# A change to a kernel

A Trainium2 kernel in raw Bass for eight cores. Each change is traced through the code before it is run; then its result is given, and at the end why.

## The inputs

The reference program's inputs, by name, type and shape, before any split over the cores:

~~~text
x: float32 [8, 512, 512]
condB_theta: float32 [8]
condB_phi: float32 [8]
itok_B_34_63: int32 [8]
fside_Bx16xSxS_0: float32 [8, 16, 512, 512]
itok_B_0_15: int32 [8]
condB_dt: float32 [8]
mask_Bx1xSxS_bk0: bool [8, 1, 512, 512]
L1_cond_W_ada: float32 [512, 1024]
L1_cond_b_ada: float32 [1024]
L1_cond_Wq: float32 [512, 512]
L1_cond_bq: float32 [512]
L1_cond_Wk: float32 [512, 512]
L1_cond_bk: float32 [512]
L1_cond_Wv: float32 [512, 512]
L1_cond_bv: float32 [512]
L1_cond_Wo: float32 [512, 512]
L1_cond_bo: float32 [512]
L1_cond_W1: float32 [512, 2048]
L1_cond_b1: float32 [2048]
L1_cond_W2: float32 [2048, 512]
L1_cond_b2: float32 [512]
L1_cond_g2: float32 [512]
L1_cond_beta2: float32 [512]
L2_cond_down_W: float32 [128, 512]
L2_cond_down_b: float32 [128]
L2_cond_up_W: float32 [512, 128]
L2_cond_up_b: float32 [512]
L2_cond_expert_W: float32 [16, 128, 128]
L2_cond_expert_b: float32 [16, 128]
L2_cond_domain_emb: float32 [16, 128]
L2_cond_ln_gamma: float32 [512]
L2_cond_ln_beta: float32 [512]
L3_cond_A_grid: float32 [2, 512, 512]
L3_cond_B_grid: float32 [3, 512, 512]
~~~

## The kernel

This version passes the check below. Parts that the changes do not touch are left out, as marked.

~~~python
import math
from contextlib import ExitStack
import concourse.bass as bass
import concourse.mybir as mybir
from concourse.alu_op_type import AluOpType as ALU
ACT = mybir.ActivationFunctionType
F32 = mybir.dt.float32
F32R = mybir.dt.float32r
BF16 = mybir.dt.bfloat16
I32 = mybir.dt.int32
U8 = mybir.dt.uint8
P = 128
S = 512
D = 512
T = S // P
DT = D // P
HEADS = 16
DH = D // HEADS
GH = P // DH
GROUPS = HEADS // GH
# ... lines 21 to 23 left out
FT = FF // P
QUARTERS = 4
FQ = FT // QUARTERS
# ... lines 27 to 51 left out
EDGE_OWN, EDGE_OTHER = [3.5, -4.5, 2.5, -0.5], [0.5, -1.5, 1.5, -0.5]
LAST = T - 1
W = D + 2
EDGE_ROWS = 2 * LAST
ORDER = (0, LAST, 1, 2)
ENDS = (1, LAST, 2, 0)
JOB_X, JOB_Q0, JOB_K0 = 0, T, T + 1
JOB_V = T + 4
# ... lines 60 to 65 left out
SLOTS = 5
RING = SLOTS * GH
SCORE_BANKS = 3
# ... lines 69 to 73 left out
def slot_project(g, which):
    if g == 1:
        return range(which - 1, which)
    first = g * T * GH - 23 + 7 * which
    return range(first, first + 4)
# ... lines 79 to 81 left out
    if stage == 0:
        return slot_taken(GROUPS - 1, 1) + 1 + (len(OUTPUT_GROUPS[0]) + 1) * j + j // 3
    return (OUTPUT_GROUPS[stage][-1] + 1) * T * GH + 2 + GH * j
# ... lines 85 to 91 stand in the diff
    return JOB_QK + 2 * (g - 2) if g >= 2 else JOB_Q0 + 2 * g
def job_k(g):
    return job_q(g) + 1
def by_rows(array):
    return array.rearrange("(p t) d -> p t d", t=T)
def identity(nc, pool, padded, ident, zeroed):
    nc.gpsimd.memset(padded[:, :], 0.0).then_inc(zeroed, 1)
    pool.wait_ge(zeroed, 1)
    return nc.gpsimd.affine_select(out=ident[:, :], in_=ident[:, :], compare_op=ALU.not_equal, fill=1.0,
# ... lines 101 to 104 left out
class Shared:
    def __init__(self, nc, ctx):
        def sb(name, shape, dt=F32):
            return ctx.enter_context(nc.sbuf_tensor(name, shape, dt))
        def sem(name):
            return ctx.enter_context(nc.semaphore(name))
        self.padded = sb("padded", [P, P + 2 * PAD])
        self.ident = self.padded[:, PAD:PAD + P]
        self.weights = sb("weights", [P, QUARTERS, 2 * DT * D], F32R)
        self.x1 = sb("x1", [P, T, D])
        self.raw = sb("raw", [P, DT, D])
        self.columns = sb("columns", [P, COLUMNS])
        self.ints = self.columns[:, COL_INTS:COL_INTS + 2].bitcast(I32)
        self.scalars = self.columns[:, COL_SCALARS:COL_SCALARS + 3]
# ... lines 119 to 125 left out
        self.banks = [ctx.enter_context(nc.psum_tensor(f"shared{i}", [P, 512], F32)) for i in range(SCORE_BANKS)]
    def slot(self, n, part, tiles=DT):
        size = DT * D
# ... lines 129 to 135 stand in the diff
            return at.enter_context(nc.sbuf_tensor("at_" + name, shape, dt))
        def sem(name):
            return ctx.enter_context(nc.semaphore("at_" + name))
        def bank(name):
            return ctx.enter_context(nc.psum_tensor("at_" + name, [P, 512], F32))
        ident, x1, raw = shared.ident, shared.x1, shared.raw
        stats, moments, rstd = shared.stats, shared.moments, shared.rstd
        wv, wq, wk, xt = ([shared.slot(n, part) for part in range(2)] for n in (SLOT_V, SLOT_QW, SLOT_KW, SLOT_X))
        bq_raw, bk = (shared.columns[:, c:c + GROUPS] for c in (COL_BQ, COL_BK))
# ... lines 145 to 155 stand in the diff
        q_stack, k_stack = [s[0] for s in stacks], [s[1] for s in stacks]
        rows = sb("rows", [P, 4, D])
        bv, bo, g2, beta2 = (rows[:, n, :] for n in (ROW_BV, ROW_BO, ROW_G2, ROW_BETA2))
        wo = sb("wo", [P, DT, D])
        masked_add, ident_bf = sb("masked_add", [P, T, S], BF16), sb("ident_bf", [P, P], BF16)
        bq = sb("bq", [P, GROUPS])
        cond_cols = sb("cond_cols", [P, 2 * DT])
        angle, turns, waves = (sb(n, [P, 2, 4]) for n in ("angle", "turns", "waves"))
        unused = sb("unused", [P, 1])
        step_x, silu = sb("step_x", [P, 2]), sb("silu", [P, DT])
        v_sb = sb("v_sb", [P, T, D])
        later_q, later_k = ([sb(f"{n}_{part}", [P, S], F32R)[:, :] for part in ("hi", "lo")] for n in "qk")
        with ExitStack() as early:
            first_q, first_k = ([sb(f"first_{n}_{part}", [P, S], F32R, at=early)[:, :] for part in ("hi", "lo")] for n in "qk")
        ctx_t = sb("ctx_t", [P, GROUPS, S])
# ... lines 171 to 174 left out
        probs = sb("probs", [P, RING, S])
# ... lines 176 to 182 left out
        ps_s = shared.banks
        ps_p = [bank(f"ps_p{i}") for i in range(2)]
        ps_x = [bank(f"ps_x{i}") for i in range(2)]
# ... lines 186 to 192 stand in the diff
        raw_in = [sem(f"raw_in{i}") for i in range(3)]
# ... lines 194 to 200 stand in the diff
        unshifted_made, values_rounded = sem("unshifted_made"), sem("values_rounded")
        mask_made, bias_masked = sem("mask_made"), sem("bias_masked")
        rounded, weights_rounded = sem("rounded"), sem("weights_rounded")
        queries_split, keys_split, values_split = sem("queries_split"), sem("keys_split"), sem("values_split")
        stacked = [[sem(f"{n}_stacked{i}") for n in "qk"] for i in range(2)]
        job_filled, job_taken = sem("job_filled"), sem("job_taken")
# ... lines 207 to 209 left out
        recip_made, recip_ready, recip_spread, recip_copied = sem("recip_made"), sem("recip_ready"), sem("recip_spread"), sem("recip_copied")
        ctx_ready, ctx_taken = sem("ctx_ready"), sem("ctx_taken")
        hid_scaled, divisor_made, hid_taken = sem("hid_scaled"), sem("divisor_made"), sem("hid_taken")
# ... lines 213 to 224 stand in the diff
            engine.dma_start(probs[:, slot * GH:(slot + 1) * GH, :],
                             bias_tiles[g * GH:(g + 1) * GH, t].rearrange("h p k -> p h k")).then_inc(bias_landed[slot], 16)
        def bias_seen(engine, s):
            engine.wait_ge(bias_landed[s % SLOTS], 16 * (s // SLOTS + 1))
        def job_bank(n):
            if n < JOB_Q0:
                return (ps_m, ps_s[2], ps_s[1], ps_s[0])[n]
            if n >= JOB_O[0]:
                return (ps_m, ps_p[0], ps_m, ps_p[1], ps_x[0], ps_p[0], ps_m, ps_x[1])[n - JOB_O[0]]
            if n in (JOB_K0 + 1, JOB_K0 + 2):
                return ps_x[JOB_K0 + 2 - n]
            if n >= JOB_QK or n % 2 == 0:
                return ps_m
            return ps_x[1] if n > JOB_K0 else ps_x[0]
        def in_shape(bank, out):
            return bank[:, :] if len(out.shape) == 2 else bank[:, :].rearrange("p (t n) -> p t n", t=T)
# ... lines 241 to 247 left out
        def stack(engine, g, which, heads):
            parts, out, order = ((q_parts(g), q_stack, (0, 0, 1)), (k_parts(g), k_stack, (0, 1, 0)))[which]
            job = (job_q, job_k)[which](g)
            engine.wait_ge(job_taken, job + 1)
            if g >= 2:
                engine.wait_ge(scores_ready, (g - 1) * T * GH)
            for head in heads:
                for row, part in enumerate(order):
                    engine.dma_start(out[g % 2][row * DH:(row + 1) * DH, head, :].bitcast(F32),
                                     parts[part][head * DH:(head + 1) * DH, :].bitcast(F32)).then_inc(stacked[g % 2][which], 16)
        with nc.Block() as block:
            @block.sync
            def _(sp):
                sp.dma_start(shared.columns[:, :], a["columns"]).then_inc(trig_in, 16)
                sp.dma_start(ada_row[:, :], a["L1_cond_b_ada"].rearrange("(o n) -> o n", o=1)).then_inc(row_in, 16)
                for i in range(2):
                    sp.dma_start(x1[:, i * HX:(i + 1) * HX, :], by_rows(a["x"])[:, i * HX:(i + 1) * HX, :]).then_inc(x_in[i], 16)
                for i in range(DT):
                    sp.dma_start(w_ada[:, i, :], a["L1_cond_W_ada"][i * P:(i + 1) * P]).then_inc(ada_in[i], 16)
# ... lines 267 to 272 left out
                def load_w1(q):
                    if q:
                        sp.wait_ge(shared.w1_split, DT * q)
                    sp.dma_start(raw[:, :, :], a["L1_cond_W1"][:, q * D:(q + 1) * D].rearrange("(t p) n -> p t n", p=P)).then_inc(shared.w1_in, 16)
                for s in range(STEPS):
                    if s < SLOTS:
                        load_bias(sp, s)
                    else:
                        sp.wait_ge(probs_turned, GH * (s - SLOTS) + GH)
                    if s == 0:
                        sp.dma_start(rows[:, ROW_BV:ROW_BO + 1, :], a["attention_rows"][ROW_BV:ROW_BO + 1].partition_broadcast(P)).then_inc(rows_in, 16)
# ... lines 284 to 292 stand in the diff
                sp.wait_ge(shared.w1_split, DT * QUARTERS)
                sp.dma_start(raw[:, :, :], a["L1_cond_W2"][0:D].rearrange("(t p) n -> p t n", p=P)).then_inc(shared.w2_in[0], 16)
            @block.gpsimd
            def _(pool):
                g_ = nc.gpsimd
                identity(nc, pool, shared.padded, ident, zeroed).then_inc(shared.ident_made, 1)
                g_.memset(shared.power[:, :], -0.5).then_inc(shared.ident_made, 1)
                g_.memset(shared.eps[:, :], EPS).then_inc(shared.ident_made, 1)
                def inverse_deviation(n):
                    t = n % T
                    pool.wait_ge(stats_made, 2 * n + 2)
                    g_.tensor_tensor(rstd[:, t:t + 1], moments[:, t, 1:2], shared.eps[:, :], ALU.add).then_inc(rstd_chain, 1)
                    pool.wait_ge(rstd_chain, n + 1)
                    g_.tensor_tensor(rstd[:, t:t + 1], rstd[:, t:t + 1], shared.power[:, :], ALU.pow).then_inc(rstd_made, 1)
                def masked(u):
# ... lines 308 to 310 left out
                    g_.tensor_tensor(tile, tile, masked_add[:, s % T, :], ALU.add).then_inc(bias_masked, 1)
# ... lines 312 to 319 left out
                for t in range(T):
                    pool.wait_ge(residual_scaled, t + 1)
                    g_.tensor_tensor(x1[:, t, :], x1[:, t, :], bo, ALU.add).then_inc(residual_made, 1)
# ... lines 323 to 331 left out
            def _(dve):
# ... lines 333 to 338 left out
                v.memset(ones[:, :], 1.0).then_inc(ones_made, 1)
# ... lines 340 to 342 left out
                for c in range(2):
                    v.tensor_scalar(angle[:, c, 0:HT], shared.columns[:, COL_FREQ:COL_FREQ + HT], step_x[:, 1:2], None,
                                    ALU.mult).then_inc(chain, 1)
# ... lines 346 to 348 left out
                for c in range(2):
                    then(v.tensor_scalar(turns[:, c, :], angle[:, c, :], 1 / (2 * math.pi), 0.25 * c, ALU.mult, ALU.add))
                then(v.tensor_scalar(turns[:, :, :], turns[:, :, :], ROUND, None, ALU.add))
                then(v.tensor_scalar(turns[:, :, :], turns[:, :, :], ROUND, None, ALU.subtract))
                for part in (TWO_PI_A, TWO_PI_B, TWO_PI_C):
                    then(v.scalar_tensor_tensor(angle[:, :, :], turns[:, :, :], -part, angle[:, :, :], ALU.mult, ALU.add))
                then(v.tensor_scalar(angle[:, 1, :], angle[:, 1, :], math.pi / 2, None, ALU.add))
                v.tensor_scalar(angle[:, :, :], angle[:, :, :], PI_IN, -PI_IN, ALU.min, ALU.max).then_inc(waved, 1)
                then(v.tensor_scalar(bq[:, :], bq_raw, DH ** -0.5, None, ALU.mult))
                dve.wait_ge(row_in, 16)
                v.tensor_scalar(ada_row[:, 0:D], ada_row[:, 0:D], 1.0, None, ALU.add).then_inc(ones_made, 1)
                dve.wait_ge(shared.ident_made, 3)
                v.tensor_copy(ident_bf[:, :], ident[:, :]).then_inc(consts, 1)
# ... lines 362 to 368 stand in the diff
                        v.scalar_tensor_tensor(second, second, cos, rot[:, 1, c, half, :], ALU.mult, ALU.subtract).then_inc(rotated, 1)
                def take_stats(i):
                    for t in range(i * HX, (i + 1) * HX):
                        dve.wait_ge(rotated, 4 * i + 4)
                        v.bn_stats(stats[:, t, :], x1[:, t, :]).then_inc(stats_made, 1)
                        dve.wait_ge(stats_made, 2 * t + 1)
                        v.bn_aggr(moments[:, t, :], stats[:, t, :]).then_inc(stats_made, 1)
                def standardise(i):
                    for t in range(i * HX, (i + 1) * HX):
                        dve.wait_ge(rstd_made, t + 1)
                        v.tensor_scalar(x1[:, t, :], x1[:, t, :], moments[:, t, 0:1], rstd[:, t:t + 1],
                                        ALU.subtract, ALU.mult).then_inc(x_ready, 1)
                rotate(0)
                take_stats(0)
                rotate(1)
# ... lines 384 to 396 stand in the diff
                    if bias is None:
                        v.tensor_tensor(lo, source, hi.bitcast(F32), ALU.subtract).then_inc(hid_taken if job in JOB_H else job_taken, 1)
                    else:
                        v.scalar_tensor_tensor(lo, source, bias, hi.bitcast(F32), ALU.add, ALU.subtract).then_inc(job_taken, 1)
                def rest_q(g):
                    take_rest(job_q(g), T + 2 * g + 1, q_parts(g)[1], q_parts(g)[0], bq[:, g:g + 1])
                def rest_k(g):
# ... lines 404 to 409 stand in the diff
                                           xt[0][:, t, :].bitcast(F32), ALU.mult, ALU.subtract).then_inc(unshifted_made, 1)
                    dve.wait_ge(unshifted_made, t + 1)
                    v.tensor_scalar(xt[1][:, t, :], unshifted[:, t, :], cond_cols[:, DT + t:DT + t + 1], None, ALU.add).then_inc(job_taken, 1)
                dve.wait_ge(weights_rounded, QUERIES_ROUNDED)
# ... lines 414 to 421 stand in the diff
                    if t == 0:
                        dve.wait_ge(rows_in, 16)
                    dve.wait_ge(job_filled, JOB_V + t + 1)
                    v.tensor_tensor(v_sb[:, t, :], job_bank(JOB_V + t)[:, :], bv, ALU.add).then_inc(job_taken, 1)
                def bias_and_max(u):
                    s, head = u // GH, u % GH
                    dve.wait_ge(scores_ready, u + 1)
                    if u in ON_POOL:
                        dve.wait_ge(bias_masked, ON_POOL.index(u) + 1)
# ... lines 431 to 433 left out
                    v.tensor_tensor_reduce(tile, ps_s[u % SCORE_BANKS][:, :], tile, -1.0, 3.0e38, ALU.add, ALU.min,
# ... lines 435 to 442 left out
                def spoil(s):
                    dve.wait_ge(scores_biased, GH * (s + 1))
                    v.tensor_scalar(spoilt[s % 2][:, :], neg_max[s % 2][:, :], 1.0e10, 0.0, ALU.mult, ALU.mult).then_inc(recip_made, 1)
# ... lines 446 to 450 left out
                def join_spoilt(s):
                    dve.wait_ge(recip_made, 2 * s + 2)
                    v.tensor_tensor(recip[s % 2][:, :], recip[s % 2][:, :], spoilt[s % 2][:, :], ALU.add).then_inc(recip_ready, 1)
                def take_ctx(s):
                    g, t = s // T, s % T
                    dve.wait_ge(recip_copied, s + 1)
                    v.tensor_tensor(ctx_t[:, g, t * P:(t + 1) * P], ps_ctx[s % 2], recip_b[s % 2][:, :],
                                    ALU.mult).then_inc(ctx_taken, 1)
                def round_w1(q, t):
                    if t == 0:
                        last = (JOB_V + T - 1, job_q(GROUPS - 1), job_k(GROUPS - 1), job_k(GROUPS - 1))[q]
                        dve.wait_ge(job_filled, last + 1)
                        dve.wait_ge(shared.w1_in, 16 * q + 16)
                    v.tensor_copy(shared.slot(q, 0)[:, t, :], raw[:, t, :]).then_inc(shared.w1_rounded, 1)
                def new_x1_a(stage, j):
# ... lines 466 to 468 left out
                    else:
                        dve.wait_ge(job_taken, n - T + 1)
                    dve.wait_ge(job_filled, n + 1)
                    v.tensor_tensor(x1[:, j, :], job_bank(n)[:, :], x1[:, j, :], ALU.add).then_inc(job_taken, 1)
                def new_x1(j):
                    dve.wait_ge(job_taken, JOB_OA + T * (EARLY_STAGES - 1) + j + 1)
                    dve.wait_ge(job_filled, JOB_O[j] + 1)
                    v.tensor_tensor(x1[:, j, :], job_bank(JOB_O[j])[:, :], x1[:, j, :], ALU.add).then_inc(job_taken, 1)
                    dve.wait_ge(job_taken, JOB_O[j] + 1)
                    v.bn_stats(stats[:, j, :], x1[:, j, :]).then_inc(stats_made, 1)
                    dve.wait_ge(stats_made, 2 * (T + j) + 1)
                    v.bn_aggr(moments[:, j, :], stats[:, j, :]).then_inc(stats_made, 1)
                def scale_normal(j):
# ... lines 482 to 485 left out
                    v.scalar_tensor_tensor(normed[j], x1[:, j, :], moments[:, j, 0:1], g2,
                                           ALU.subtract, ALU.mult).then_inc(hid_scaled, 1)
                def rest_h(j):
                    take_rest(JOB_H[j], T + 2 * GROUPS + j + 1, columns_of(h[1], j), columns_of(h[0], j))
                last_steps = UNITS + TAKE + 2
# ... lines 491 to 498 stand in the diff
                    if t % GH == 0 and 1 <= step <= STEPS:
                        join_spoilt(step - 1)
# ... lines 501 to 513 left out
                    for q, at in enumerate(W1_AT):
                        if 0 <= t - at - 1 < DT and q not in W1_ON_POOL:
# ... lines 516 to 536 left out
            def _(act):
                def round_job(job, out, bias=0.0):
                    if job in JOB_H:
                        act.wait_ge(hid_filled, JOB_H.index(job) + 1)
                    else:
                        act.wait_ge(job_filled, job + 1)
                    source = in_shape(job_bank(job), out)
                    nc.scalar.activation(out, source, ACT.Identity, bias=bias).then_inc(rounded, 1)
# ... lines 545 to 558 left out
                def take_turned(u):
# ... lines 560 to 563 left out
                    nc.scalar.copy(probs_t[s % 2][:, head, :, :].rearrange("p t k -> p (t k)"),
                                   ps_p[u % 2][:, :]).then_inc(turned_taken[u % 2], 1)
                def copy_recip(s):
# ... lines 567 to 569 left out
                    nc.scalar.copy(recip_b[s % 2][:, :], ps_recip[s % 2]).then_inc(recip_copied, 1)
                act.wait_ge(ones_made, 1)
                nc.scalar.activation(unused[0:1, :], ones[:, 0:1], ACT.Sin)
                act.wait_ge(waved, 1)
                nc.scalar.activation(waves[:, :, :], angle[:, :, :], ACT.Sin).then_inc(waved, 1)
                def turn_x(i):
                    half = slice(i * HX, (i + 1) * HX)
# ... lines 577 to 588 stand in the diff
                    nc.scalar.activation(w[0], source, ACT.Identity, scale=scale).then_inc(weights_rounded, 1)
                def round_x(t):
# ... lines 591 to 600 stand in the diff
                act.wait_ge(mask_landed, 16)
                nc.scalar.activation(masked_add[:, :, :], mask_in[:, :, :], ACT.Identity, scale=MASKED).then_inc(mask_made, 1)
                nc.scalar.activation(unused[:, :], shared.power[:, :], ACT.Exp)
# ... lines 604 to 606 left out
                for t in range(UNITS + TAKE):
# ... lines 608 to 610 left out
                        if t == slot_taken(g, 1):
                            round_k(g)
                    if 0 <= t - TAKE < UNITS and (t - TAKE) % GH not in DVE_HEADS:
# ... lines 614 to 621 stand in the diff
                    if t >= CONTEXT and (t - CONTEXT) % GH == 0:
                        copy_recip((t - CONTEXT) // GH)
                for s in range((UNITS + TAKE - CONTEXT - 1) // GH + 1, STEPS - 1):
                    copy_recip(s)
                def make_divisor(j):
# ... lines 627 to 629 left out
                    nc.scalar.activation(divisors[j], ident[:, :], ACT.Identity, scale=rstd[:, j:j + 1]).then_inc(divisor_made, 1)
# ... lines 631 to 638 left out
            def _(pe):
                def bank_free(n):
                    before = [k for k in range(n) if job_bank(k) is job_bank(n)]
                    if before:
                        pe.wait_ge(job_taken, before[-1] + 1)
# ... lines 644 to 647 left out
                def job(n, products, first=0, last=None):
                    last = len(products) if last is None else last
                    if first == 0:
                        bank_free(n)
                    for k in range(first, last):
                        lhs, rhs = products[k]
                        product = nc.tensor.matmul(job_bank(n)[:, :], lhs, rhs, start=(k == 0), stop=(k == len(products) - 1))
                    if last == len(products):
                        product.then_inc(job_filled, 1)
# ... lines 657 to 663 left out
                def turn_tile(n, source):
                    bank_free(n)
                    for t in range(DT):
                        last = nc.tensor.transpose(job_bank(n)[:, t * P:(t + 1) * P], source[:, t * P:(t + 1) * P], ident[:, :])
                    last.then_inc(job_filled, 1)
                def scores(u):
                    s, head = u // GH, u % GH
                    g, t = s // T, s % T
                    if u == 0:
                        pe.wait_ge(mask_made, 1)
                        pe.wait_ge(consts, 1)
                        pe.wait_ge(job_taken, JOB_K0 + 1)
# ... lines 676 to 694 left out
                def turn(u):
                    pe.wait_ge(probs_ready, u + 1)
                    if u < 2:
                        pe.wait_ge(residual_scaled, T)
                    if u >= 2:
                        pe.wait_ge(turned_taken[u % 2], u // 2)
                    for t in range(T):
                        last = nc.tensor.transpose(ps_p[u % 2][:, t * P:(t + 1) * P],
                                                   probs[:, u % RING, t * P:(t + 1) * P], ident[:, :])
                    last.then_inc(probs_turned, 1)
                def context(s):
                    g = s // T
                    if s < 2:
                        pe.wait_ge(job_taken, JOB_V + T)
# ... lines 709 to 712 left out
                    for t in range(T):
                        for head in range(GH):
                            col = g * P + head * DH
                            last = nc.tensor.matmul(ps_ctx[s % 2][head * DH:(head + 1) * DH, :], v_sb[:, t, col:col + DH],
                                                    probs_t[s % 2][:, head, t, :], start=(t == 0), stop=(t == T - 1))
                    last.then_inc(ctx_ready, 1)
                def spread(s):
                    pe.wait_ge(recip_ready, s + 1)
                    for head in range(GH):
                        last = nc.tensor.matmul(ps_recip[s % 2][head * DH:(head + 1) * DH, :],
                                                recip[s % 2][:, head:head + 1].to_broadcast([P, DH]), ident[:, :],
                                                start=True, stop=True)
                    last.then_inc(recip_spread, 1)
                def turn_normed(j):
# ... lines 727 to 730 left out
                    for last, source, matrix in ((False, beta2, ident[:, :]), (True, normed[j], divisors[j])):
# ... lines 732 to 734 left out
                        for t in range(DT):
                            product = nc.tensor.matmul(job_bank(n)[:, t * P:(t + 1) * P], source[:, t * P:(t + 1) * P], matrix,
                                                       start=not last and t == 0, stop=last and t == DT - 1)
# ... lines 738 to 747 left out
                def keep_warm(count):
                    for _ in range(count):
                        nc.tensor.matmul(ps_ctx[0], ident[:, :], ident[:, :], start=True, stop=True)
                pe.wait_ge(shared.ident_made, 3)
                keep_warm(WARM_UP[0])
                def cond_rows(lhs, rhs, start=False, stop=False):
# ... lines 754 to 777 stand in the diff
                        if j == T - 1:
                            turned.then_inc(job_filled, 1)
                keep_warm(WARM_UP[-1])
                for which, landed in ((1, KEYS_ROUNDED), (0, QUERIES_ROUNDED)):
# ... lines 782 to 785 left out
                    for t in range(DT):
                        pe.wait_ge(job_taken, JOB_X + t + 1)
# ... lines 788 to 825 left out
EXPERTS_AT = (FQ - 1, FQ, 2 * FQ - 1, 2 * FQ)
FED = SCORE_BANKS
FIRST_TOKENS, LAST_TOKENS = slice(0, S // 2), slice(S // 2, S)
def feed(nc, shared, h, i, tokens):
# ... lines 830 to 832 left out
    for k, (lhs, rhs) in enumerate(pairs):
        last = nc.tensor.matmul(shared.banks[i % SCORE_BANKS][:, tokens], lhs, rhs, start=(k == 0 and tokens.start == 0),
                                stop=(k == len(pairs) - 1 and tokens.stop == S))
    return last
def feed_forward(nc, a, shared, h, out_dram):
    with ExitStack() as ctx:
        def sb(name, shape, dt=F32, at=ctx):
            return at.enter_context(nc.sbuf_tensor("ff_" + name, shape, dt))
        def sem(name):
            return ctx.enter_context(nc.semaphore("ff_" + name))
        def bank(name):
            return ctx.enter_context(nc.psum_tensor("ff_" + name, [P, 512], F32))
        ident, x1, raw, columns = shared.ident, shared.x1, shared.raw, shared.columns
# ... lines 846 to 869 left out
        LOWER = 32
# ... lines 871 to 891 left out
        row_chain, rows_made, cols_made, edge_chain = sem("row_chain"), sem("rows_made"), sem("cols_made"), sem("edge_chain")
# ... lines 893 to 905 left out
        with nc.Block() as block:
            @block.sync
            def _(sp):
                def load_w2(n, out):
                    sp.dma_start(out[:, :, :], a["L1_cond_W2"][n * D:(n + 1) * D].rearrange("(t p) n -> p t n", p=P)).then_inc(shared.w2_in[n % 2], 16)
# ... lines 911 to 933 left out
                def load_edge(n, edge, row):
                    first = edge * LOWER + 2 * n
                    sp.dma_start(edge_rows[first:first + 2, :], by_row[row:row + 1, ORDER[n], :, :]).then_inc(edge_in, 16)
                for n in range(LAST):
                    sp.wait_ge(rows_made, 2 * n + 2)
# ... lines 939 to 941 left out
                for n, t in enumerate(ENDS):
                    sp.wait_ge(out_ready, n + 1)
                    sp.dma_start(by_rows(out_dram)[:, t, :], x1[:, t, :]).then_inc(stored, 16)
                sp.wait_ge(stored, 16 * T)
            @block.gpsimd
            def _(pool):
                g_ = nc.gpsimd
                pool.wait_ge(rows_in, 16)
                for n, t in enumerate(ORDER):
                    pool.wait_ge(turned, n + 1)
                    g_.tensor_tensor(x1[:, t, :], x1[:, t, :], up_b, ALU.add).then_inc(x2_biased, 1)
                    if n == LAST:
                        pool.wait_ge(rows_made, 2 * LAST)
                        g_.tensor_tensor(neighbours[:, :], dn(t - 1), up(t + 1), ALU.add).then_inc(neighbours_made, 1)
                    pool.wait_ge(stats_made, 2 * n + 2)
                    g_.tensor_tensor(rstd[:, t:t + 1], moments[:, t, 1:2], shared.eps[:, :], ALU.add).then_inc(rstd_chain, 1)
# ... lines 958 to 965 left out
                    for u in range(2):
                        g_.tensor_tensor(cols[:, u, 1:D + 1], by_col[:, t, u, :], x1[:, t, :], ALU.mult).then_inc(cols_made, 1)
                    pool.wait_ge(centred, n + 1)
                    g_.tensor_tensor(centre[:, t, :], centre[:, t, :], x1[:, t, :], ALU.mult).then_inc(centre_made, 1)
                pool.wait_ge(centre_made, CENTRES[LAST] - 1)
                pool.wait_ge(neighbours_made, 1)
                g_.tensor_tensor(centre[:, t, :], centre[:, t, :], neighbours[:, :], ALU.add).then_inc(centre_made, 1)
            @block.vector
            def _(dve):
# ... lines 975 to 997 left out
                def rest_w2(n, half, split):
                    dve.wait_ge(w2_rounded, n + 1)
                    tiles = slice(half * FQ // 2, (half + 1) * FQ // 2)
                    v.tensor_tensor(shared.slot(n, 1)[:, tiles], (raw, raw2)[n % 2][:, tiles, :], shared.slot(n, 0)[:, tiles].bitcast(F32),
                                    ALU.subtract).then_inc(split, 1)
# ... lines 1003 to 1006 left out
                def downwards(grids, before):
                    dve.wait_ge(grid_chain, before)
                    v.scalar_tensor_tensor(grids[:, :, 1, :], grids[:, :, 1, :], 2.0, grids[:, :, 0, :],
                                           ALU.mult, ALU.subtract).then_inc(grid_chain, 1)
                for i in range(FT):
# ... lines 1012 to 1020 left out
                    if i in EXPERTS_AT:
                        first = EXPERTS_AT.index(i) * FQ
# ... lines 1023 to 1036 left out
                def add(out, first, second):
# ... lines 1038 to 1068 left out
                def row_fields(n):
# ... lines 1070 to 1073 left out
                    v.scalar_tensor_tensor(q[:, 1:D + 1], mix_grid[:, :], quarter_dt[:, 0:1], f, ALU.mult, ALU.mult).then_inc(row_chain, 1)
                    for field_of in (dn, up):
                        v.scalar_tensor_tensor(field_of(t), field_of(t), half_dt[:, 0:1], f, ALU.mult, ALU.mult).then_inc(row_chain, 1)
                    dve.wait_ge(row_chain, before + 1)
                    v.tensor_tensor(q[:, 0:W:D + 1], q[:, 1:D + 1:D - 1], q[:, 2:D:D - 3], ALU.subtract).then_inc(row_chain, 1)
                    dve.wait_ge(row_chain, before + 4)
                    v.scalar_tensor_tensor(q[:, 0:W:D + 1], q[:, 0:W:D + 1], 3.0, q[:, 3:D - 1:D - 5], ALU.mult, ALU.add).then_inc(row_chain, 1)
                    dve.wait_ge(row_chain, before + 5)
                    v.tensor_tensor(last_slope if n == LAST else slope[:, :], q[:, 2:W], q[:, 0:D], ALU.subtract).then_inc(row_chain, 1)
# ... lines 1083 to 1085 left out
                    v.scalar_tensor_tensor(dn(t), slope[:, :], -1.0, dn(t), ALU.mult, ALU.add).then_inc(rows_made, 1)
                    add(up(t), slope[:, :], up(t)).then_inc(rows_made, 1)
                def edge_columns(n):
                    dve.wait_ge(cols_made, 2 * n + 2)
                    for c, (out, first) in enumerate(((0, 1), (D + 1, D + 1 - T))):
                        v.tensor_tensor(col_p[:, c, :, :], cols[:, :, first:first + T],
                                        edges[:, c, :].rearrange("p (a k) -> p a k", a=2), ALU.mult).then_inc(edge_chain, 1)
                    for c, out in enumerate((0, D + 1)):
                        dve.wait_ge(edge_chain, 4 * n + c + 1)
                        v.tensor_reduce(cols[:, 1 - c, out:out + 1], col_p[:, c, :, :], mybir.AxisListType.XY, ALU.add).then_inc(edge_chain, 1)
                def add_columns(n, u, signal):
# ... lines 1097 to 1103 left out
                    v.scalar_tensor_tensor(c, neighbours_of, half_dt[:, 0:1], c, ALU.mult, ALU.add).then_inc(signal, 1)
# ... lines 1105 to 1122 left out
            def _(act):
                def round_w2(n):
                    act.wait_ge(ff_filled, FQ * (n + 1))
                    act.wait_ge(shared.w2_in[n % 2], 16 * (n // 2 + 1))
                    nc.scalar.copy(shared.slot(n, 0), (raw, raw2)[n % 2][:, :, :]).then_inc(w2_rounded, 1)
                for i in range(FT):
# ... lines 1129 to 1131 left out
                    for out in (act32[:, i % 2, :], acts[0][:, i, :]):
                        nc.scalar.activation(out, ps_f[i % 3][:, :], ACT.Gelu_apprx_sigmoid,
                                             bias=columns[:, COL_B1 + i:COL_B1 + i + 1]).then_inc(gelu_made, 1)
# ... lines 1135 to 1138 left out
                for n, t in enumerate(ORDER):
                    act.wait_ge(turned, n + 1)
                    nc.scalar.copy(x2t[:, :, :].rearrange("p t n -> p (t n)"), ps_t[:, :]).then_inc(x2t_taken, 1)
                    act.wait_ge(down_done, n + 1)
                    nc.scalar.activation(low[:, :], ps_d[:, 0:P], ACT.Gelu,
                                         bias=columns[:, COL_DOWN_B:COL_DOWN_B + 1]).then_inc(low_made, 1)
                    act.wait_ge(mix_done, n + 1)
                    nc.scalar.activation(mixed[:, :], ps_d[:, P:2 * P], ACT.Identity, bias=shift[:, 0:1]).then_inc(mixed_made, 1)
                    act.wait_ge(grids_made, 2)
                    nc.scalar.activation(centre[:, t, :], centre[:, t, :], ACT.Identity, scale=minus_half_dt[:, 0:1], bias=1.0).then_inc(centred, 1)
                    act.wait_ge(f_made, n + 1)
                    nc.scalar.copy(x1[:, t, :], ps_u[:, :]).then_inc(f_copied, 1)
                act.wait_ge(up_done, T)
                for n, diagonal in enumerate(slope_diagonals):
                    weight = columns[:, COL_EDGE + 4 + n:COL_EDGE + 5 + n]
                    nc.scalar.activation(diagonal, ident[:, :], ACT.Identity, scale=weight).then_inc(slope_diagonals_made, 1)
                for t in ENDS:
# ... lines 1156 to 1164 left out
                    nc.scalar.activation(x1[:, t, :], tile, ACT.Relu).then_inc(out_ready, 1)
            @block.tensor
            def _(pe):
                for i in range(FT):
# ... lines 1169 to 1172 left out
                    last = feed(nc, shared, h, i, LAST_TOKENS if i < FED else slice(0, S))
                    last.then_inc(ff_filled, 1)
                def turn_x2(n):
# ... lines 1176 to 1178 left out
                    for k in range(DT):
                        last = nc.tensor.transpose(ps_t[:, k * P:(k + 1) * P], x1[:, ORDER[n], k * P:(k + 1) * P], ident[:, :])
                    last.then_inc(turned, 1)
                def down(n):
# ... lines 1183 to 1185 left out
                    for k in range(DT):
                        last = nc.tensor.matmul(ps_d[:, 0:P], down_t[:, k, :], x2t[:, k, :], start=(k == 0), stop=(k == DT - 1))
                    last.then_inc(down_done, 1)
# ... lines 1189 to 1199 left out
                for n, t in enumerate(ORDER):
                    if n >= 2:
                        pe.wait_ge(x2_made, n - 1)
                    for i in range(FT):
# ... lines 1204 to 1211 left out
                        for k, (lhs, rhs) in enumerate(three([acts[k][:, i, t * P:(t + 1) * P] for k in range(2)],
                                                             [w2[i // FQ][k][:, i % FQ, :] for k in range(2)])):
                            last = nc.tensor.matmul(acc[n % 2][:, :], lhs, rhs, start=(i == 0 and k == 0), stop=(i == FT - 1 and k == 2))
                    last.then_inc(acc_filled, 1)
                def add_to(out, matrix, rows_of, start=False, stop=False):
                    return nc.tensor.matmul(out[:, :], matrix, rows_of, start=start, stop=stop)
                def keep_warm(n):
                    for _ in range(KEEP_WARM[n]):
                        nc.tensor.matmul(ps_t[:, 0:P], ident[:, :], ident[:, :], start=True, stop=True)
                turn_x2(LAST)
                pe.wait_ge(rows_made, 2 * 2)
# ... lines 1223 to 1231 left out
                pe.wait_ge(rows_made, 2 * LAST)
# ... lines 1233 to 1238 left out
                add_to(mid_out, half_diagonal[:, :], cols[:, 1, 0:D]).then_inc(cols_read, 1)
# ... lines 1240 to 1253 left out
                add_to(mid_out, ident[:, :], last_slope, stop=True).then_inc(mid_filled, 1)
# ... lines 1255 to 1257 left out
WHOLE = ['L1_cond_W_ada', 'L1_cond_b_ada', 'L1_cond_Wq', 'L1_cond_Wk', 'L1_cond_Wv', 'L1_cond_Wo', 'L1_cond_W1',
         'L1_cond_W2', 'L1_cond_b2', 'L3_cond_A_grid', 'L3_cond_B_grid']
def constants():
    import numpy as np
    own, other = EDGE_OWN, EDGE_OTHER
# ... lines 1263 to 1265 left out
    for n, t in enumerate(ORDER):
        for edge, pair in enumerate(weights(t)):
            row = (0, P - 1)[edge]
# ... lines 1269 to 1288 left out
def kernel(**inputs):
# ... lines 1290 to 1292 left out
    given = {n: np.asarray(x) for n, x in inputs.items()}
    made = constants()
    def column(vector):
        return vector.reshape(-1, P).T
    def keys_by_tile(array):
        return array.reshape(*array.shape[:-1], P, T).swapaxes(-1, -2).reshape(array.shape)
    same = {n: given[n] for n in WHOLE}
    shared_columns = np.concatenate([column(given["L1_cond_b1"]), column(given["L1_cond_bq"]), column(given["L1_cond_bk"]),
                                      column(given["L2_cond_down_b"]), column(made["freqs"]),
                                      given["L2_cond_expert_b"].T, given["L2_cond_domain_emb"].T, made["edge_diagonals"]], axis=1)
    same["attention_rows"] = np.stack([given["L1_cond_bv"], given["L1_cond_bo"], given["L1_cond_g2"], given["L1_cond_beta2"]])
    same["adapter_rows"] = np.stack([given["L2_cond_up_b"], given["L2_cond_ln_gamma"], given["L2_cond_ln_beta"]])
    same["experts_t"] = given["L2_cond_expert_W"].transpose(2, 0, 1)
    same["down_t"], same["up_t"] = given["L2_cond_down_W"].T, given["L2_cond_up_W"].T
    same.update({n: made[n] for n in ("expert_ids", "edge_weights", "edge_rows")})
    def columns_of(c):
        ints = np.array([given["itok_B_34_63"][c], given["itok_B_0_15"][c]], np.int32).view(np.float32)
# ... lines 1310 to 1318 stand in the diff
    nc = bacc.Bacc("TRN2", target_bir_lowering=False, num_devices=1, dynamic_dma_scratch_size=512)
    args = {n[3:]: nc.dram_tensor(n, x.shape, mybir.dt.from_np(x.dtype), kind="ExternalInput").ap()
            for n, x in per_core[0].items()}
    out = nc.dram_tensor("out_0", (S, D), F32, kind="ExternalOutput").ap()
    program(nc, args, out)
    results = run_bass_kernel_spmd(nc, per_core, core_ids=list(range(CORES))).results
    return np.stack([r["out_0"] for r in results])
~~~

## The check

Each version is built for the chip and then run in the instruction-level simulator with its race detector on. The run must end, and the outputs must be finite and agree with the reference within bounds. A version can fail by a data race, a semaphore race, a deadlock, NaN or inf, wrong values, a read of memory that it has not written, or a refusal by the build. The simulator fills memory that was never written with NaN and refuses most reads of bytes that still belong to an earlier tile.

## Change 1, to the kernel above

~~~diff
--- before.py
+++ after.py
@@ -85,7 +85,7 @@
 def slot_o(j):
     return UNITS + (0, GH, GH + 2, GH + 3)[j]
 W1_ON_POOL = (0, QUARTERS - 1)
-W1_AT, W1_LOADED = (14, 30, 43, 53), (SLOTS - 1, 8, 11, 14)
+W1_AT, W1_LOADED = (14, 30, 43, 53), (8, 11, 14)
 W1_FIRST_REST = 23
 ON_POOL = range(3, UNITS, 2)
 def job_q(g):
@@ -129,7 +129,7 @@
         return self.weights[:, n, part * size:(part + 1) * size].rearrange("p (t n) -> p t n", t=tiles)
 SLOT_V, SLOT_QW, SLOT_KW, SLOT_X = range(4)
 KEYS_ROUNDED, QUERIES_ROUNDED = 1, 2
-WARM_UP, KEEP_WARM = (24, 0, 0, 2, 2, 4), (4, 6)
+WARM_UP, KEEP_WARM = (16, 10, 0, 0, 2, 2, 12), (4, 6)
 def attention(nc, a, shared, h):
     with ExitStack() as ctx:
         def sb(name, shape, dt=F32, at=ctx):
@@ -145,11 +145,13 @@
         KR = 3 * DH
         with ExitStack() as early:
             w_ada = sb("w_ada", [P, DT, 2 * D], at=early)
-            rot = sb("rot", [P, 2, 2, T, P], at=early)
-            unshifted = rot[:, :, :, :, :].rearrange("p a b t n -> p (a b t n)").rearrange("p (t n) -> p t n", t=DT)
             mask_in = sb("mask_in", [P, T, S], U8, at=early)
             ada_row = sb("ada_row", [1, 2 * D], at=early)
             ones = sb("ones", [1, P], at=early)
+            sb("beside_stacks", [P, 3 * DT * S - DT * 2 * D - T * S // 4 - 2 * D - P], at=early)
+            rot = sb("rot", [P, 2, 2, T, P], at=early)
+            unshifted = rot[:, :, :, :, :].rearrange("p a b t n -> p (a b t n)").rearrange("p (t n) -> p t n", t=DT)
+            diagonal = unshifted[:, 0:2, :].rearrange("p c (t n) -> p c t n", t=DT)
         with ExitStack() as late:
             sb("under_h", [P, 2 * DT * S], at=late)
         stacks = [[sb(f"{n}_stack{i}", [KR, GH, S], F32R) for n in "qk"] for i in range(2)]
@@ -186,7 +188,6 @@
         ps_ctx, ps_recip = ([bank[:, n * P:(n + 1) * P] for bank in ps_x] for n in range(2))
         ps_m = bank("ps_m")
         scale_row, shift_row = ps_p
-        ps_cols = ps_x[1][:, 0:2 * DT]
         trig_in, row_in, rows_in, wo_in = sem("trig_in"), sem("row_in"), sem("rows_in"), sem("wo_in")
         norm_rows_in = sem("norm_rows_in")
         ada_in = [sem(f"ada_in{i}") for i in range(DT)]
@@ -194,7 +195,7 @@
         x_in, mask_landed = [sem(f"x_in{i}") for i in range(2)], sem("mask_landed")
         bias_landed = [sem(f"bias_landed{i}") for i in range(SLOTS)]
         zeroed, consts, chain, waved = sem("zeroed"), sem("consts"), sem("chain"), sem("waved")
-        ones_made, cond_made, cond_taken, rows_made = sem("ones_made"), sem("cond_made"), sem("cond_taken"), sem("rows_made")
+        ones_made, cond_made, cond_chain, cond_taken = sem("ones_made"), sem("cond_made"), sem("cond_chain"), sem("cond_taken")
         turned_x, rotated = sem("turned_x"), sem("rotated")
         stats_made, rstd_chain, rstd_made, x_ready = sem("stats_made"), sem("rstd_chain"), sem("rstd_made"), sem("x_ready")
         residual_made, residual_chain, residual_scaled = sem("residual_made"), sem("residual_chain"), sem("residual_scaled")
@@ -213,12 +214,12 @@
         hid_filled = sem("hid_filled")
         STACKS = 16 * 3 * GH
         FIRST, SECOND = range(GH // 2), range(GH // 2, GH)
-        STACK_AT = {SLOTS - 1: [(g, 0, heads) for g in range(2) for heads in (FIRST, SECOND)]}
+        STACK_AT = {}
         for n in range(2, GROUPS):
             for after, which, heads in zip((3, 4, 5, 6), (0, 0, 1, 1), (FIRST, SECOND) * 2):
                 STACK_AT.setdefault((n - 1) * T + after, []).append((n, which, heads))
         bias_tiles = a["fside_Bx16xSxS_0"].rearrange("h (p t) k -> h t p k", t=T)
-        x4 = x1[:, :, :].rearrange("p t (f c) -> p t f c", c=4)
+        x4 = x1[:, :, :].rearrange("p t (c f) -> p t c f", c=4)
         HX = T // 2
         def load_bias(engine, s):
             g, t, slot = s // T, s % T, s % SLOTS
@@ -284,9 +285,13 @@
                     for group, which, heads in STACK_AT.get(s, []):
                         stack(sp, group, which, heads)
                     if s in W1_LOADED:
-                        load_w1(W1_LOADED.index(s))
+                        load_w1(W1_LOADED.index(s) + 1)
                     if s == SLOTS - 1:
+                        stack(sp, 0, 0, range(GH))
+                        load_w1(0)
+                        stack(sp, 1, 0, range(GH))
                         sp.dma_start(wo[:, :, :], by_tiles("L1_cond_Wo")).then_inc(wo_in, 16)
+                        stack(sp, 1, 1, range(GH))
                         sp.dma_start(shared.ids[:, :], a["expert_ids"].partition_broadcast(P)).then_inc(shared.expert_in, 16)
                         sp.dma_start(shared.experts[:, :, :], a["experts_t"]).then_inc(shared.expert_in, 16)
                         sp.dma_start(rows[:, ROW_G2:ROW_BETA2 + 1, :], a["attention_rows"][ROW_G2:ROW_BETA2 + 1].partition_broadcast(P)).then_inc(norm_rows_in, 16)
@@ -362,7 +367,7 @@
                 def rotate(i):
                     half = slice(i * HX, (i + 1) * HX)
                     for c in range(2):
-                        first, second = x4[:, half, :, 2 * c], x4[:, half, :, 2 * c + 1]
+                        first, second = x4[:, half, 2 * c, :], x4[:, half, 2 * c + 1, :]
                         cos = waves[:, 1, HT + c:HT + c + 1]
                         dve.wait_ge(turned_x, 4 * i + 2 * c + 2)
                         v.scalar_tensor_tensor(first, first, cos, rot[:, 0, c, half, :], ALU.mult, ALU.add).then_inc(rotated, 1)
@@ -384,13 +389,25 @@
                 standardise(0)
                 take_stats(1)
                 standardise(1)
+                def take_columns():
+                    dve.wait_ge(cond_made, 1)
+                    for c, row in enumerate((scale_row, shift_row)):
+                        v.tensor_tensor(diagonal[:, c, :, :], row[:, :].rearrange("p (n t) -> p t n", t=DT),
+                                        ident[:, :].rearrange("p (o n) -> p o n", o=1).to_broadcast([P, DT, P]), ALU.mult).then_inc(cond_chain, 1)
+                    for c in range(2):
+                        dve.wait_ge(cond_chain, c + 1)
+                        v.tensor_reduce(cond_cols[:, c * DT:(c + 1) * DT], diagonal[:, c, :, :],
+                                        mybir.AxisListType.X, ALU.add).then_inc(cond_taken, 1)
+                    dve.wait_ge(cond_taken, 2)
+                def in_order(row):
+                    return row.rearrange("p (f c) -> p f c", c=4)
                 def scale_residual(t):
                     if t == 0:
-                        dve.wait_ge(job_filled, JOB_X + DT)
-                        dve.wait_ge(rows_made, 1)
-                    v.tensor_tensor(x1[:, t, :], x1[:, t, :], scale_row[:, :], ALU.mult).then_inc(residual_chain, 1)
+                        dve.wait_ge(job_taken, JOB_X + DT)
+                    v.tensor_tensor(in_order(unshifted[:, t, :]), x1[:, t, :].rearrange("p (c f) -> p f c", c=4),
+                                    in_order(scale_row[:, :]), ALU.mult).then_inc(residual_chain, 1)
                     dve.wait_ge(residual_chain, t + 1)
-                    v.tensor_tensor(x1[:, t, :], x1[:, t, :], shift_row[:, :], ALU.add).then_inc(residual_scaled, 1)
+                    v.tensor_tensor(x1[:, t, :], unshifted[:, t, :], shift_row[:, :], ALU.add).then_inc(residual_scaled, 1)
                 def take_rest(job, nth, lo, hi, bias=None):
                     dve.wait_ge(rounded, nth)
                     source = in_shape(job_bank(job), lo)
@@ -404,6 +421,7 @@
                     take_rest(job_k(g), T + 2 * g + 2, k_parts(g)[1], k_parts(g)[0], bk[:, g:g + 1])
                 def columns_of(part, j):
                     return part[:, :, j * P:(j + 1) * P]
+                take_columns()
                 for t in range(DT):
                     dve.wait_ge(rounded, t + 1)
                     v.scalar_tensor_tensor(unshifted[:, t, :], job_bank(JOB_X + t)[:, :], cond_cols[:, t:t + 1],
@@ -414,8 +432,6 @@
                 v.scalar_tensor_tensor(wq[1], raw_q, DH ** -0.5, wq[0].bitcast(F32), ALU.mult, ALU.subtract).then_inc(queries_split, 1)
                 dve.wait_ge(raw_in[2], 16)
                 v.tensor_copy(wv[0], raw_v).then_inc(values_rounded, 1)
-                for t in range(HX):
-                    scale_residual(t)
                 rest_q(0)
                 rest_k(0)
                 def take_v(t):
@@ -491,8 +507,9 @@
                 for t in range(last_steps):
                     if t < UNITS:
                         bias_and_max(t)
-                    if HX <= t + HX < T:
-                        scale_residual(t + HX)
+                    if t < HX:
+                        for i in range(t * HX, (t + 1) * HX):
+                            scale_residual(i)
                     if 0 <= t - TAKE < UNITS and (t - TAKE) % GH in DVE_HEADS:
                         take_turned(t - TAKE)
                     step = t // GH - 1
@@ -577,12 +594,12 @@
                     act.wait_ge(x_in[i], 16)
                     for c in range(2):
                         sin = waves[:, 0, HT + c:HT + c + 1]
-                        nc.scalar.activation(rot[:, 0, c, half, :], x4[:, half, :, 2 * c + 1], ACT.Identity, scale=sin).then_inc(turned_x, 1)
-                        nc.scalar.activation(rot[:, 1, c, half, :], x4[:, half, :, 2 * c], ACT.Identity, scale=sin).then_inc(turned_x, 1)
+                        nc.scalar.activation(rot[:, 0, c, half, :], x4[:, half, 2 * c + 1, :], ACT.Identity, scale=sin).then_inc(turned_x, 1)
+                        nc.scalar.activation(rot[:, 1, c, half, :], x4[:, half, 2 * c, :], ACT.Identity, scale=sin).then_inc(turned_x, 1)
                 act.wait_ge(waved, 2)
-                turn_x(0)
                 nc.scalar.activation(silu[:, :].rearrange("p (c t) -> p c t", c=2), waves[:, :, 0:HT],
                                      ACT.Silu).then_inc(waved, 1)
+                turn_x(0)
                 turn_x(1)
                 def round_weights(landed, source, w, scale=1.0):
                     act.wait_ge(landed, 16)
@@ -591,10 +608,8 @@
                     act.wait_ge(job_filled, JOB_X + t + 1)
                     nc.scalar.activation(xt[0][:, t, :], job_bank(JOB_X + t)[:, :], ACT.Identity, scale=cond_cols[:, t:t + 1],
                                          bias=cond_cols[:, DT + t:DT + t + 1]).then_inc(rounded, 1)
-                act.wait_ge(cond_made, 1)
-                nc.scalar.copy(cond_cols[:, :], ps_cols).then_inc(cond_taken, 1)
                 round_weights(raw_in[1], raw_k, wk)
-                act.wait_ge(cond_taken, 1)
+                act.wait_ge(cond_taken, 2)
                 for t in range(DT):
                     round_x(t)
                 round_weights(raw_in[0], raw_q, wq, DH ** -0.5)
@@ -614,8 +629,8 @@
                         take_turned(t - TAKE)
                     if t < UNITS:
                         exponent(t)
-                    if t < 2 * GH:
-                        stack(act, t // GH, 1, [t % GH])
+                    if t < GH:
+                        stack(act, 0, 1, [t])
                     if t >= TAKE and (t - TAKE) % GH == GH - 1 and (t - TAKE) // GH + SLOTS < STEPS:
                         act.wait_ge(probs_turned, t - TAKE + 1)
                         load_bias(act, (t - TAKE) // GH + SLOTS)
@@ -754,24 +769,16 @@
                     for c, out in enumerate((scale_row, shift_row)):
                         last = nc.tensor.matmul(out[:, :], lhs, rhs[:, c * D:(c + 1) * D], start=start, stop=stop)
                     return last
-                def cond_columns(lhs, rhs, start=False, stop=False):
-                    for n in range(2 * DT):
-                        last = nc.tensor.matmul(ps_cols[:, n:n + 1], lhs[:, n * P:(n + 1) * P], rhs, start=start and n == 0,
-                                                stop=stop and n == 2 * DT - 1)
-                    return last
                 pe.wait_ge(ones_made, 2)
-                cond_columns(ada_row, ones[:, 0:1], start=True)
                 cond_rows(ones[:, :], ada_row, start=True)
+                keep_warm(WARM_UP[1])
                 pe.wait_ge(waved, 3)
                 for t in range(DT):
                     pe.wait_ge(ada_in[t], 16)
-                    columns = cond_columns(w_ada[:, t, :], silu[:, t:t + 1], stop=t == LAST)
-                    if t == LAST:
-                        columns.then_inc(cond_made, 1)
                     made = cond_rows(silu[:, t:t + 1].to_broadcast([P, P]), w_ada[:, t, :], stop=t == LAST)
-                made.then_inc(rows_made, 1)
+                made.then_inc(cond_made, 1)
                 for j in range(T):
-                    keep_warm(WARM_UP[1 + j])
+                    keep_warm(WARM_UP[2 + j])
                     pe.wait_ge(x_ready, j + 1)
                     for t in range(DT):
                         turned = nc.tensor.transpose(job_bank(JOB_X + t)[:, j * P:(j + 1) * P], x1[:, j, t * P:(t + 1) * P], ident[:, :])
@@ -1310,9 +1317,15 @@
         scalars = np.array([given["condB_theta"][c], given["condB_phi"][c], given["condB_dt"][c]], np.float32)
         rows = np.broadcast_to(np.concatenate([scalars, ints]), (P, 5))
         return np.concatenate([shared_columns, rows], axis=1)
+    def by_component(array, axis):
+        shape = array.shape
+        split = array.reshape(*shape[:axis], shape[axis] // 4, 4, *shape[axis + 1:])
+        return split.swapaxes(axis, axis + 1).reshape(shape)
+    for n in ("Wq", "Wk", "Wv"):
+        same["L1_cond_" + n] = by_component(given["L1_cond_" + n], 0)
     per_core = []
     for c in range(CORES):
-        own = {"x": given["x"][c], "fside_Bx16xSxS_0": keys_by_tile(given["fside_Bx16xSxS_0"][c]),
+        own = {"x": by_component(given["x"][c], 1), "fside_Bx16xSxS_0": keys_by_tile(given["fside_Bx16xSxS_0"][c]),
                "mask": keys_by_tile(given["mask_Bx1xSxS_bk0"][c, 0]),
                "columns": columns_of(c)}
         per_core.append({f"in_{n}": np.ascontiguousarray(x) for n, x in {**same, **own}.items()})
~~~

### Trace

1. The diff, hunk by hunk.
- `W1_LOADED` loses its first entry. `WARM_UP` goes from 6 to 7 entries.
- `rot`/`unshifted` move behind a pad `beside_stacks`. `diagonal` is a view of `unshifted[:, 0:2]`.
- `ps_cols` is dropped. `rows_made` becomes `cond_chain`.
- `STACK_AT` starts empty, and `x4` is component-major.
- SP: stack(0,0), `load_w1(0)`, stack(1,0), `wo`, stack(1,1).
- DVE: `rotate` indices change, `take_columns` is new, `scale_residual` goes through `unshifted`, and all four calls move into loop trips 0 and 1.
- ACT: `turn_x` indices change, silu comes first, the `ps_cols` copy goes, and stacking is limited to group 0 keys.
- PE: `cond_columns` goes, and `cond_made` now rides on the last row matmul.
- Host: `x` and the rows of Wq, Wk, Wv are permuted by component.

2. Warm-up indices. There are seven entries: `WARM_UP[0]`, `[1]`, `[2 + j]` for j = 0..3 giving 2..5, and `[-1]` = 6. All are in range. `keep_warm(WARM_UP[1])` writes `ps_ctx[0]`, a part of `ps_x[0]`, while the rows accumulate in `ps_p`. The banks are different, so no open group loses its bits.

3. W1 loads. q = 0 is issued at s = 4 by name; s = 8, 11, 14 give q = 1, 2, 3. Each q > 0 waits `w1_split >= 4*q`, so the order on `w1_in` is kept. Does q = 0 now overwrite `raw` too early? It follows `stack(sp, 0, 0, ...)`, which waits `job_taken >= job_q(0) + 1` = 5. That increment comes from `rest_q(0)`, behind the printed DVE reads of `raw_q` and `raw_v` on a queue that the Trainium skill calls strict FIFO. PE also goes through keys before queries in the printed loop. Whether a raw tensor aliases `shared.raw` is in lines left out; the printed readers are ordered.

4. Layout, in floats. `w_ada` 4096, `mask_in` 512, `ada_row` 1024, `ones` 128, and the pad 6144 - 4096 - 512 - 1024 - 128 = 384, so `rot` starts at 6144 and ends at 8192. The stacks are 2048 each in the order q0, k0, q1, k1, so k1 takes 6144..8192. The region does not grow, and `rot`/`unshifted` lies exactly under `k_stack[1]`. `mask_in`, `ada_row` and `ones` are now under q1, and `w_ada` is under q0 and k0.

5. Do the q1 copies overwrite `mask_in` early? They wait `job_taken >= 7`. That needs ACT's rounding of job 6, which comes after K0 and therefore after the setup on ACT's in-order queue. `ones` and `ada_row` are read by PE before the transposes that feed job 6. This closes.

6. Do the k1 copies overwrite `unshifted` while `scale_residual` uses it? `stack(sp, 1, 1, ...)` waits `job_taken >= 8`, the increment of `rest_k(1)`. The residual runs `if t < HX: for i in range(t * HX, (t + 1) * HX)`: tiles 0, 1 at t = 0 and 2, 3 at t = 1. `slot_project(1, 1)` is range(0, 1), so PE projects k1 in trip 0. ACT takes it at `t == slot_taken(g, 1)`, whose body is left out, as is the DVE line calling `rest_k(1)`. With taking one trip after projection, t = 1, the DVE call stands below the residual block, because the printed top of the loop holds `bias_and_max(t)` followed at once by the residual. FIFO order then places `job_taken` = 8 behind the last read of `unshifted`. No printed line contradicts this, but it is the tightest access.

7. `take_columns`. `cond_made` is on the last `shift_row` matmul; the Trainium skill says matmuls complete in program order, so `scale_row` is complete as well. The product takes one PSUM input (the row) and one SBUF input (`ident` broadcast to [128, 4, 128]), which is legal for VectorE. `diagonal[p, c, t, n]` = row[4n + t] * ident[p, n]; reducing over n leaves row[4p + t] in `cond_cols[p, c*4 + t]`. Each reduce waits `cond_chain >= c + 1`. ACT waits `cond_taken` 2, the full count.

8. Reuse of the `rot` bytes by `diagonal`. ACT's writes precede DVE's reads through `turned_x`. DVE's last reads raise `rotated` to 8, and `take_stats(1)` waits for 4*1 + 4 = 8 before this point. The `unshifted[:, t, :]` writes of the x loop follow `dve.wait_ge(cond_taken, 2)`, so both reductions have read. This closes without a gap.

9. Permutation values. Host `by_component` puts original feature 4f + c at c*128 + f. `x4[:, half, 2 * c, :]` is [128, 2, 128], matching `rot[:, 0, c, half, :]`, and it pairs the same components as before. Mean and variance ignore order. Transposed tile t, partition p holds feature 4p + t: the row order of the permuted weights and the index of `cond_cols[p, t]`. `W_ada` is unpermuted, so both rows stay in original order.

10. Residual values. `in_order(unshifted[:, t, :])` is [128, f, c] at 4f + c, `x1` is read as "p (c f) -> p f c", and `scale_row` at 4f + c. The product lands in original order, and the second op adds `shift_row` plainly after `residual_chain >= t + 1`. Each op has one PSUM input. `x1` is read fully before being overwritten. The first trip waits `job_taken >= 4`: the four `xt[1]` ops have read `unshifted`, and through `rounded` and `job_filled` PE's transposes of `x1` are done.

11. Deadlock. Could the later residual starve PE? `turn(u)` for u < 2 waits `residual_scaled` = 4, which old code also reached at t = 1 (tiles 2 and 3 at trips 0 and 1). DVE reaches it needing scores 0 and 1 only, and there are three score banks. SP blocks for `job_taken` 7 and 8 with biases 0..4 already issued, so those jobs proceed. DVE waits `cond_made`, which needs ada rows and silu; silu needs only `waved` = 2 and raises it to 3. No cycle appears.

12. Stack counts. `stacked[0][0]`, `[1][0]` and `[1][1]` each get 4 heads * 3 rows * 16 = 192 = `STACKS` from SP. `stacked[0][1]` gets the same from ACT over t = 0..3. The totals are unchanged.

13. Weighing. No printed line yields a fault. The riskiest access is the k1 stack landing on `unshifted`; the wait `engine.wait_ge(job_taken, job + 1)` in `stack`, with the residual placed ahead of the trip-1 taking on DVE, closes it, subject to the unseen placement of `rest_k(1)`. Were that placement earlier, a data race would be met first. The forecast is a pass.

Verdict before the run: it passes the check (chance of passing: 76 in 100).

### Result

The version passed the check. It also gave the right result on a Trainium2 chip.

## Why change 1 passed

A near version read memory that it had not written, or went out of bounds:

~~~text
RuntimeError: Attempt to read data for sbuf tensor at_rot (id: 20) accessed memory that's potentially conflicting with
  - at_q_stack0 (line 136, 
~~~

From that version to this one:

~~~diff
--- before.py
+++ after.py
@@ -145,11 +145,12 @@
         KR = 3 * DH
         with ExitStack() as early:
-            rot = sb("rot", [P, 2, 2, T, P], at=early)
-            unshifted = rot[:, :, :, :, :].rearrange("p a b t n -> p (a b t n)").rearrange("p (t n) -> p t n", t=DT)
-            diagonal = unshifted[:, 0:2, :].rearrange("p c (t n) -> p c t n", t=DT)
             w_ada = sb("w_ada", [P, DT, 2 * D], at=early)
             mask_in = sb("mask_in", [P, T, S], U8, at=early)
             ada_row = sb("ada_row", [1, 2 * D], at=early)
             ones = sb("ones", [1, P], at=early)
+            sb("beside_stacks", [P, 3 * DT * S - DT * 2 * D - T * S // 4 - 2 * D - P], at=early)
+            rot = sb("rot", [P, 2, 2, T, P], at=early)
+            unshifted = rot[:, :, :, :, :].rearrange("p a b t n -> p (a b t n)").rearrange("p (t n) -> p t n", t=DT)
+            diagonal = unshifted[:, 0:2, :].rearrange("p c (t n) -> p c t n", t=DT)
         with ExitStack() as late:
             sb("under_h", [P, 2 * DT * S], at=late)
~~~

The tightest place is the memory under `unshifted`. `scale_residual` now writes its product there and reads it back in loop trips 0 and 1, when stack copies may already be running. The code decides the case: what was written through a view may be read only until the tensor laid over it is written.

In the passing version `w_ada` (4096 floats), `mask_in` (512), `ada_row` (1024), `ones` (128) and a pad of 384 put `rot` at 6144..8192, the place of k_stack1. Its first writer, `stack(sp, 1, 1, range(GH))`, waits `job_taken` >= 8, the count that `rest_k(1)` completes. Where DVE calls that is left out; likely it follows the residual.

The near version put `rot` first, at 0..2048, under `at_q_stack0`. There `stack(sp, 0, 0, range(GH))` needs only `job_taken` >= 5. `rest_q(0)` gives that before the loop, so the copies may land before the residual has finished. The message names a read of `at_rot` against `at_q_stack0`; the only printed read of those bytes after `rest_q(0)` is the residual's second operation, which reads `unshifted[:, t, :]`. The near version on a chip: not run.

The trace in hindsight. The forecast was right. Step 6 decided it, naming k_stack1 over `unshifted` as "the tightest access" and `job_taken` >= 8 as its guard; the near version's message shows that overlap does matter. The layout of step 4 recounts: 4096 + 512 + 1024 + 128 + 384 = 6144. No step that bears on the verdict is false. Step 1 overstates one move: tiles 2 and 3 of the residual were already in trips 0 and 1, as step 11 says, so only the two calls ahead of the loop moved into it. Step 6 rested on left-out lines, the definition of `slot_taken` and the DVE call of `rest_k(1)` (the ACT line under `if t == slot_taken(g, 1):` is printed, `round_k(g)`), and guessed "taking one trip after projection"; step 3 rested on the unseen definitions of the raw views. The pass settles both doubts for the simulator, and the correct chip result agrees with it.

To carry over. When a scratch view that shares bytes with later tensors gets a later use, find which of those tensors lies over it and check that the wait before its first write comes after the view's last read.
